# Conditioned tanh RNN, state-space block, LSTM and low-rank adapted linear layer

A Trainium2 kernel in Tile, and a series of changes to it. Each change is traced through the code, then its result is given.

`do_pass(c)` runs four stages over 32-step chunks: the tanh RNN for chunk c + 2, the state-space block for c + 1, the LSTM for c and the adapted output layer for c - 1. Passes -2 to 0 fill this pipeline and do the weight preparation listed in `early`; a `For_i` of twelve unrolled passes covers 1 to 24, and seven passes follow. Within each of the 32 slots, jobs are called at the places "pe", "gap" and "end", and `early` jobs run just before "end". PSUM holds one accumulator for the RNN, two for the LSTM, two `fill` slots and one slot each for `pb`, `po` and `ada`. `layer` serves in turn as staging for `Wh2`, for the adapter's weights and for the four adapted matrices, and Tile derives the semaphores from the order of these accesses.

## The inputs

The reference program's inputs, by name, type and shape:

~~~text
x: float32 [4, 1024, 512]
cond_1024: float32 [4, 512]
L0_cond_Wx: float32 [512, 512]
L0_cond_Wh: float32 [512, 512]
L0_cond_b: float32 [512]
L1_cond_conv_b: float32 [512]
L1_cond_Wp: float32 [512, 128]
L1_cond_bp: float32 [128]
L1_cond_Ws: float32 [512, 64]
L1_cond_bs: float32 [64]
L1_cond_A_log: float32 [64]
L1_cond_dt_log: float32 [64]
L1_cond_Wo: float32 [64, 512]
L1_cond_bo: float32 [512]
L2_cond_Wx: float32 [512, 2048]
L2_cond_Wh: float32 [512, 2048]
L2_cond_b: float32 [2048]
L3_cond_base_layer: float32 [512, 512]
L3_cond_w1: float32 [512, 512]
L3_cond_b1: float32 [512]
L3_cond_w2: float32 [512, 8192]
L3_cond_b2: float32 [8192]
L3_cond_ln_g: float32 [512]
L3_cond_ln_b: float32 [512]
~~~

## The kernel

This version passes the check below.

~~~python
from contextlib import ExitStack
import concourse.bass as bass
import concourse.tile as tile
from concourse import mybir
from concourse._compat import with_exitstack
from concourse.masks import make_identity
F32 = mybir.dt.float32
BF16 = mybir.dt.bfloat16
AF = mybir.ActivationFunctionType
ALU = mybir.AluOpType
PSUM = bass.MemoryType.PSUM
P = 128
B, T, D = 4, 1024, 512
KC = D // P
TC = 32
NCHUNK = T // TC
TOK = TC * B
TG = 8
CT = 32
TAPS = B
NG = 4 * KC
NS = 64
RANK = 8
WR = 2
W2_BUFS = 4
NP = 3
EPS = 1e-5
XBUFS = 3
UNROLL = 12
LOOPED = 25
SERIES = [1.0 / (2 * n + 1) for n in range(1, 8)]
@with_exitstack
def cond_resid_kernel(ctx: ExitStack, tc: tile.TileContext, a: dict, out: bass.AP):
    nc = tc.nc
    ctx.enter_context(tc.manual_schedule())
    const = ctx.enter_context(tc.tile_pool(name="const", bufs=1))
    state = ctx.enter_context(tc.tile_pool(name="state", bufs=1))
    work = ctx.enter_context(tc.tile_pool(name="work", bufs=1))
    small = ctx.enter_context(tc.tile_pool(name="small", bufs=2))
    psum = ctx.enter_context(tc.tile_pool(name="psum", bufs=1, space=PSUM))
    def load(pool, name, shape, src, eng):
        t = pool.tile(shape, F32, name=name, tag=name)
        eng.dma_start(out=t, in_=src)
        return t
    def quads(eng, dst, src):
        for j in range(4):
            eng.dma_start(out=dst[CT * j : CT * (j + 1)], in_=src[j])
    def load_rows(pool, name, src, n, eng):
        t = pool.tile([P, KC, n], F32, name=name, tag=name)
        quads(eng, t, src.rearrange("(j c q) n -> j q c n", j=4, c=KC))
        return t
    def load_vec(pool, name, src, m, eng):
        t = pool.tile([P, m, KC], F32, name=name, tag=name)
        quads(eng, t, src)
        return t
    xin = [state.tile([P, KC, TC, B], F32, name=f"xin{i}", tag=f"xin{i}") for i in range(XBUFS)]
    xw0 = [state.tile([P, KC, TC, B], F32, name=f"xw0{i}", tag=f"xw0{i}") for i in range(2)]
    h0 = [state.tile([P, KC, TC, B], F32, name=f"h0{i}", tag=f"h0{i}") for i in range(2)]
    x2 = [state.tile([P, KC, TC, B], F32, name=f"x2{i}", tag=f"x2{i}") for i in range(2)]
    xw2 = [state.tile([P, 4, KC, TC, B], F32, name=f"xw2{i}", tag=f"xw2{i}") for i in range(2)]
    h2 = [state.tile([P, KC, TC, NP, B], F32, name=f"h2{i}", tag=f"h2{i}") for i in range(2)]
    def turns(n, name, shape):
        return [state.tile(shape, F32, name=f"{name}{i}", tag=f"{name}{i}") for i in range(n)]
    tt2 = [turns(2, f"tt2{m}", [P, 4, 2, B + CT]) for m in range(2)]
    gc = [turns(4, f"gc{m}", [P, 5, 2, B]) for m in range(2)]
    prod = [turns(2, f"prod{m}", [P, 2, 2, B]) for m in range(2)]
    th2 = [turns(4, f"th2{m}", [P, 2, B]) for m in range(2)]
    tt0 = turns(1, "tt0", [P, KC, CT])
    pre0 = turns(2, "pre0", [P, KC, B])
    x1 = state.tile([P, KC, 3 + TC, B], F32, name="x1", tag="x1")
    s1 = state.tile([NS, B], F32, name="s1", tag="s1")
    def load_x(c, src):
        quads(nc.sync, xin[c % XBUFS].rearrange("p c t b -> p c (t b)"),
              src.rearrange("(c q) (j n) -> j q c n", c=KC, j=4))
    columns = lambda name: a[name].rearrange("(c q) j -> j q c", c=KC).unsqueeze(2)
    b0 = load_vec(const, "b0", a["b0"].rearrange("j (c q) -> j q c", q=CT).unsqueeze(2), 1, nc.scalar)
    condT = const.tile([P, KC, B], F32, name="condT", tag="condT")
    quads(nc.scalar, condT, a["condT"].rearrange("(c q) j b -> j q c b", c=KC))
    load_x(0, a["xT"][0])
    wx0 = load_rows(const, "wx0", a["Wx0"], D, nc.sync)
    wh0 = load_rows(const, "wh0", a["Wh0"], D, nc.scalar)
    prep_ctx = ExitStack()
    prep = prep_ctx.enter_context(tc.tile_pool(name="prep", bufs=1))
    vec = const.tile([P, 4], F32, name="vec", tag="vec")
    nc.gpsimd.dma_start(out=vec[:NS, 0:1], in_=a["vec"][:, 0:1])
    nc.gpsimd.dma_start(out=vec[NS:, 0:1], in_=a["vec"][:, 1:2])
    nc.gpsimd.dma_start(out=vec[:NS, 1:4], in_=a["vec"][:, 2:5])
    ln_g = load_vec(prep, "ln_g", columns("ln_gT"), 1, nc.gpsimd)
    ln_b = load_vec(prep, "ln_b", columns("ln_bT"), 1, nc.gpsimd)
    bm1 = load(prep, "bm1", [P, KC], a["bm1T"], nc.gpsimd)
    bm2 = load(prep, "bm2", [P, 2, KC, RANK], a["bm2T"], nc.gpsimd)
    conv_b = load_vec(const, "conv_b", columns("conv_bT"), 1, nc.gpsimd)
    bo = load_vec(const, "bo", a["bo"].rearrange("j (c q) -> j q c", q=CT).unsqueeze(2), 1, nc.gpsimd)
    b2 = const.tile([P, 4, KC], F32, name="b2", tag="b2")
    for g in range(4):
        quads(nc.gpsimd, b2[:, g], a["b2"].rearrange("(g j) (c q) -> g j q c", g=4, q=CT)[g])
    load_x(1, a["xT"][1])
    load_x(2, a["xT"][2])
    layer = const.tile([P, B, KC, D], F32, name="layer", tag="layer")
    for c in (1, 0, 2, 3):
        quads(nc.sync, layer[:, c], a["Wh2"].rearrange("(j c q) (g n) -> j c q g n", j=4, c=KC, g=4)[:, c])
    wh2 = [const.tile([P, KC, 4 * D], BF16, name=f"wh2{i}", tag=f"wh2{i}") for i in range(NP)]
    wp = const.tile([P, TAPS, KC, 2 * NS], F32, name="wp", tag="wp")
    quads(nc.sync, wp[:, TAPS - 1], a["Wp"].rearrange("(j c q) n -> j q c n", j=4, c=KC))
    ws = load_rows(const, "ws", a["Ws"], NS, nc.sync)
    wo = load(const, "wo", [NS, D], a["Wo"], nc.sync)
    wx2 = load_rows(const, "wx2", a["Wx2"], 4 * D, nc.sync)
    w1 = layer[:, 1]
    base = layer[:, B - 1]
    w2 = {}
    def load_w2(j):
        n = j % W2_BUFS
        w = layer[:, 2 * (n // 2), 2 * (n % 2) : 2 * (n % 2) + 2].rearrange("p a n -> p (a n)")
        w2[j] = w.rearrange("p (r k n) -> p r k n", r=WR, k=KC)
        nc.sync.dma_start(out=w, in_=a["w2T"][j])
    NW2 = 2 * KC * RANK // WR
    def load_late():
        quads(nc.sync, w1, a["w1"].rearrange("(j c q) n -> j q c n", j=4, c=KC))
        for j in range(W2_BUFS):
            load_w2(j)
        quads(nc.sync, base, a["base"].rearrange("(j c q) n -> j q c n", j=4, c=KC))
    def upper(x):
        return x.bitcast(BF16)[..., 1::2]
    def split(h, n):
        nc.vector.tensor_tensor(h[:, :, n], h[:, :, n - 1], upper(h[:, :, n - 1]), ALU.subtract)
    ident = const.tile([P, P], F32, name="ident", tag="ident")
    make_identity(nc, ident)
    for h in h0:
        nc.vector.memset(h[:, :, TC - 1, :], 0.0)
    nc.vector.tensor_copy(h0[1][:, :, TC - 1, :], condT)
    nc.vector.tensor_scalar(h2[1][:, :, TC - 1, 0, :], condT, 2.0, None, ALU.mult)
    for n in range(1, NP):
        split(h2[1][:, :, TC - 1], n)
    for m in range(2):
        nc.vector.memset(gc[m][0][:, 4], 0.0)
    nc.vector.memset(x1[:, :, 0:3, :], 0.0)
    nc.vector.memset(s1, 0.0)
    acc0 = psum.tile([P, P], F32, name="acc0", tag="acc0")
    acc2 = [psum.tile([P, 2 * P], F32, name=f"acc2{i}", tag=f"acc2{i}") for i in range(2)]
    for t in (acc0, *acc2):
        nc.vector.memset(t, 0.0)
    def softplus_parts(dst, z, n, tag, cut=1):
        def tmp(what):
            return small.tile([NS, n], F32, name=f"{tag}{what}", tag=f"{tag}{what}", bufs=1)
        e, u, w, p = (tmp(x) for x in "euwp")
        v = nc.vector
        jobs = [
            lambda: v.scalar_tensor_tensor(e, z, -1.0, z, ALU.mult, ALU.min),
            lambda: nc.scalar.activation(e, e, AF.Exp),
            lambda: v.tensor_scalar(u, e, 2.0, None, ALU.add),
        ]
        for q in range(cut):
            cols = slice(q * n // cut, (q + 1) * n // cut)
            jobs.append(lambda cols=cols: v.reciprocal(u[:, cols], u[:, cols]))
        jobs += [
            lambda: v.tensor_mul(u, u, e),
            lambda: v.tensor_mul(w, u, u),
            lambda: v.tensor_scalar(p, w, 2.0 * SERIES[-1], None, ALU.mult),
        ]
        for s in SERIES[-2::-1]:
            jobs.append(lambda s=s: v.scalar_tensor_tensor(p, p, 2.0 * s, w, ALU.add, ALU.mult))
        jobs += [
            lambda: v.scalar_tensor_tensor(p, p, 2.0, u, ALU.add, ALU.mult),
            lambda: v.scalar_tensor_tensor(dst, z, 0.0, p, ALU.max, ALU.add),
        ]
        return jobs
    sp = const.tile([NS, 2], F32, name="sp", tag="sp")
    dt = sp[:, 1:2]
    dec1 = const.tile([NS, 1], F32, name="dec1", tag="dec1")
    decay = const.tile([NS, TC], F32, name="decay", tag="decay")
    def prepare_decay():
        for f in softplus_parts(sp, vec[:NS, 2:4], 2, "p"):
            f()
        nc.vector.tensor_mul(dec1, sp[:, 0:1], dt)
        nc.vector.tensor_scalar(dec1, dec1, -1.0, 1.0, ALU.mult, ALU.add)
        nc.vector.tensor_copy(decay, dec1.to_broadcast([NS, TC]))
    def fold_conv():
        whole = wp[:, TAPS - 1]
        ps = bank("pp", [P, 1])
        for k in range(KC):
            nc.tensor.matmul(ps, whole[:, k], conv_b[:, 0, k : k + 1], start=(k == 0), stop=(k == KC - 1))
        nc.vector.tensor_add(vec[:, 0:1], vec[:, 0:1], ps)
        for tap in range(TAPS):
            for k in range(KC):
                nc.gpsimd.tensor_scalar(wp[:, tap, k], whole[:, k], condT[:, k, tap : tap + 1], None, ALU.mult)
    b2s = const.tile([P, 4, KC], F32, name="b2s", tag="b2s")
    def scale_b2():
        nc.vector.tensor_scalar(b2s[:, 0:3], b2[:, 0:3], 0.5, None, ALU.mult)
        nc.vector.tensor_copy(b2s[:, 3], b2[:, 3])
    def split_wh2(k, g):
        w, scale, cols = layer[:, k, g], 0.5 if g == 3 else 0.25, slice(g * D, (g + 1) * D)
        part = [x[:, k, cols] for x in wh2]
        left = xw2[1][:, 2 + g % 2].rearrange("p c t b -> p (c t b)")
        def first():
            nc.scalar.activation(part[0], upper(w), AF.Copy, scale=scale)
            nc.vector.scalar_tensor_tensor(left, w, scale, part[0], ALU.mult, ALU.subtract)
        def second():
            nc.scalar.copy(part[1], upper(left))
            nc.vector.tensor_tensor(part[2], left, part[1], ALU.subtract)
        return first, second
    def bank(name, shape, tag="fill", bufs=2):
        return psum.tile(shape, F32, name=name, tag=tag, bufs=bufs)
    def tiled(dst, columns, x, first=True, final=True, tiles=4):
        for j in range(tiles):
            nc.tensor.matmul(dst[CT * j : CT * (j + 1)], columns(j), x, start=first, stop=final)
    def project0(c, m):
        ps = bank("proj0", [P, TOK])
        def mm():
            for k in range(KC):
                tiled(
                    ps, lambda j: wx0[:, k, P * j + CT * m : P * j + CT * (m + 1)], xin[c % XBUFS][:, k],
                    k == 0, k == KC - 1,
                )
        def end():
            nc.scalar.activation(
                xw0[c % 2][:, m].rearrange("p t b -> p (t b)"), ps, AF.Identity, bias=b0[:, 0, m : m + 1]
            )
        return mm, end
    def input_mm(c, n, k, ps):
        tok = x2[c % 2][:, k, TG * n : TG * (n + 1), :].rearrange("p t b -> p (t b)")
        w = wx2[:, k].rearrange("p (g j n) -> p j g n", g=4, j=4)
        for j in range(4):
            nc.tensor.matmul(ps[CT * j : CT * (j + 1), :], tok, w[:, j], start=(k == 0), stop=(k == KC - 1))
    def input_turn(c, n, g, ps):
        nc.vector.transpose(
            xw2[c % 2][:, g : g + 2, :, TG * n : TG * (n + 1), :].rearrange("p g c t b -> p (g c) (t b)"),
            ps[:, g * P : (g + 2) * P],
        )
    def input_bias(c, n, g, m):
        x = xw2[c % 2][:, g, m, TG * n : TG * (n + 2), :]
        nc.scalar.activation(x, x, AF.Identity, bias=b2s[:, g, m : m + 1], scale=1.0 if g == 3 else 0.5)
    def rnn_mm(c, t):
        h = h0[c % 2] if t else h0[(c - 1) % 2]
        for k in range(KC):
            for j in range(4):
                nc.tensor.matmul(
                    acc0[CT * j : CT * j + B, :],
                    h[:, k, (t - 1) % TC, :], wh0[:, k, j * P : (j + 1) * P],
                    start=(k == 0), stop=(k == KC - 1),
                )
    def rnn_pre(c, t):
        tt, pre = tt0[0], pre0[t % 2]
        nc.vector.transpose(tt.rearrange("p c b -> p (c b)"), acc0)
        nc.vector.tensor_add(pre, xw0[c % 2][:, :, t, :], tt[:, :, :B])
    def rnn_h(c, t):
        nc.scalar.activation(h0[c % 2][:, :, t, :], pre0[t % 2], AF.Tanh)
    def lstm_mm(c, t, kh, mh, ks=(0, 1)):
        h = h2[c % 2] if t else h2[(c - 1) % 2]
        for k in (2 * kh + x for x in ks):
            parts = upper(h[:, k, (t - 1) % TC].rearrange("p s b -> p (s b)"))
            for n in range(NP):
                w = wh2[n][:, k].rearrange("p (g n) -> p g n", g=4)
                for j in range(4):
                    n0 = P * j + 2 * CT * mh
                    nc.tensor.matmul(
                        acc2[mh][CT * j : CT * j + NP * B, :], parts, w[:, :, n0 : n0 + 2 * CT],
                        start=(k == 0 and n == 0), stop=(k == KC - 1 and n == NP - 1),
                    )
    def lstm_input(c, t, m):
        nc.scalar.copy(tt2[m][t % 2][:, :, :, :B], xw2[c % 2][:, :, 2 * m : 2 * m + 2, t, :])
    class Half:
        def __init__(self, c, t, m):
            self.m, self.tt, self.gc, self.th = m, tt2[m][t % 2], gc[m][t % 4], th2[m][t % 4]
            self.prod, self.c = prod[m][t % 2], gc[m][(t + 1) % 4][:, 4]
            self.out = h2[c % 2][:, 2 * m : 2 * m + 2, t]
        def transpose(self):
            nc.vector.transpose(
                self.tt[:, :, :, B:].rearrange("p g c b -> p (g c) b"), acc2[self.m]
            )
        def sum(self):
            nc.vector.tensor_reduce(
                self.gc[:, :4].rearrange("p g c b -> p (g c) b"),
                self.tt[:, :, :, : (1 + NP) * B].rearrange("p g c (s b) -> p (g c) b s", b=B),
                axis=mybir.AxisListType.X, op=ALU.add,
            )
        def gates(self):
            nc.scalar.activation(self.gc[:, :4], self.gc[:, :4], AF.Tanh)
        def products(self):
            nc.vector.scalar_tensor_tensor(
                self.prod, self.gc[:, 0:2], 1.0, self.gc[:, 3:5], ALU.add, ALU.mult
            )
        def cell(self):
            nc.vector.scalar_tensor_tensor(
                self.c, self.prod[:, 1], 0.5, self.prod[:, 0], ALU.mult, ALU.add
            )
        def tanh(self):
            nc.scalar.activation(self.th, self.c, AF.Tanh, scale=0.5)
        def h(self):
            nc.vector.scalar_tensor_tensor(
                self.out[:, :, 0], self.gc[:, 2], 1.0, self.th, ALU.add, ALU.mult
            )
        def split(self, n):
            split(self.out, n)
    def ssm_jobs(c):
        x, h, po = xin[c % XBUFS], h0[c % 2], {}
        v, act = nc.vector, nc.scalar
        def sm(name):
            return small.tile([NS, TOK], F32, name=name, tag=name, bufs=1)
        jobs = [
            (m // 2, ("gap", "end")[m % 2], lambda m=m: v.tensor_add(x1[:, m, 3:, :], x[:, m], h[:, m]))
            for m in range(KC)
        ]
        pb = bank("pb", [P, 2, TOK], tag="pb", bufs=1)
        def taps(k):
            for tap in range(TAPS):
                tiled(
                    pb[:, 0, :], lambda j: wp[:, tap, k, CT * j : CT * (j + 1)], x1[:, k, tap : tap + TC, :],
                    tap == 0 and k == 0, tap == TAPS - 1 and k == KC - 1,
                )
        def skip():
            for k in range(KC):
                tiled(
                    pb[:, 1, :], lambda j: ws[:, k, CT * j : CT * (j + 1)], x1[:, k, 3:, :],
                    k == 0, k == KC - 1, tiles=NS // CT,
                )
        cg, z, e, u, w, p = (sm(n) for n in ("cg", "z", "e", "u", "w", "p"))
        bt, vv, y = z, e, w
        v3, y3 = (t.rearrange("p (t b) -> p t b", b=B) for t in (vv, y))
        y_last = y3[:, TC - 1, :]
        jobs += [(1 + k, "pe", lambda k=k: taps(k)) for k in range(KC)]
        jobs.append((5, "pe", skip))
        def turn(n):
            cols = slice(n * TOK // 4, (n + 1) * TOK // 4)
            v.reciprocal(u[:, cols], u[:, cols])
        jobs += [
            (4, "end", lambda: act.activation(z, pb[:NS, 0, :], AF.Identity, bias=vec[:NS, 0:1])),
            (4, "end", lambda: act.activation(e, pb[:NS, 0, :], AF.Abs, bias=vec[:NS, 0:1])),
            (5, "end", lambda: act.activation(e, e, AF.Exp, scale=-1.0)),
            (5, "end", lambda: act.activation(u, e, AF.Copy, bias=2.0)),
            (6, "end", lambda: act.activation(cg, pb[NS:, 0, :], AF.Tanh, bias=vec[NS:, 0:1])),
            (7, "end", lambda: v.tensor_mul(u, u, e)),
            (7, "end", lambda: v.tensor_mul(w, u, u)),
            (7, "end", lambda: act.activation(p, w, AF.Copy, scale=2.0 * SERIES[-1])),
            (12, "end", lambda: act.copy(s1, y_last)),
        ]
        chain = [lambda q=q: v.scalar_tensor_tensor(p, p, 2.0 * q, w, ALU.add, ALU.mult) for q in SERIES[-2::-1]]
        chain += [
            lambda: v.scalar_tensor_tensor(p, p, 2.0, u, ALU.add, ALU.mult),
            lambda: v.scalar_tensor_tensor(bt, z, 0.0, p, ALU.max, ALU.add),
            lambda: v.scalar_tensor_tensor(vv, pb[:NS, 1, :], vec[:NS, 1:2], bt, ALU.add, ALU.mult),
        ]
        for b in range(B):
            chain.append(lambda b=b: v.tensor_tensor_scan(
                y3[:, :, b], decay, v3[:, :, b], s1[:, b : b + 1], ALU.mult, ALU.add
            ))
        chain += [
            lambda: v.scalar_tensor_tensor(y, y, dt, cg, ALU.mult, ALU.mult),
        ]
        place = lambda n: ("gap", "end", "end")[n % 3]
        jobs += [(6 + n // 3, place(n), lambda n=n: turn(n)) for n in range(4)]
        jobs += [(8 + n // 3, place(n), f) for n, f in enumerate(chain)]
        def out_mm():
            po[0] = bank("ssm_out", [P, KC, TOK], tag="po", bufs=1)
            for m in range(KC):
                tiled(po[0][:, m, :], lambda j: wo[:, P * j + CT * m : P * j + CT * (m + 1)], y)
        def x2_end(m):
            v.scalar_tensor_tensor(
                x2[c % 2][:, m].rearrange("p t b -> p (t b)"), po[0][:, m, :], bo[:, 0, m : m + 1],
                x1[:, m, 3:, :].rearrange("p t b -> p (t b)"), ALU.add, ALU.add,
            )
        jobs += [
            (13, "pe", out_mm),
            *((13 + m // 2, "end", lambda m=m: x2_end(m)) for m in range(KC)),
            (14, "end", lambda: act.copy(x1[:, :, 0:3, :], x1[:, :, TC : TC + 3, :])),
        ]
        return jobs
    hid = prep.tile([P, KC, B], F32, name="hid", tag="hid")
    xab = xw2[1][:, 0:2].rearrange("p g c t b -> p (g c t b)").rearrange(
        "p (h b r) -> p h b r", b=B, r=32
    )
    nc.gpsimd.memset(xab, 0.0)
    xr = w1.rearrange("p k (a r n) -> p (k a) r n", a=2, n=P // 2).rearrange(
        "p (h d) r n -> p h d r n", h=2
    )
    raw = [work.tile([P, D], F32, name=f"raw{i}", tag=x) for i, x in enumerate(("x3", "x4"))]
    for r in raw:
        nc.gpsimd.memset(r, 0.0)
    def adapt_norm():
        nc.vector.tensor_copy(
            xab[:, :, :, :RANK],
            bm2.rearrange("p h k r -> p (h k) r").unsqueeze(2).to_broadcast([P, 2 * KC, B, RANK]),
        )
        ones = xw2[1][:, 2, 0].rearrange("p t b -> p (t b)")
        nc.vector.memset(ones, 1.0 / D)
        ps = bank("pp", [P, KC, B])
        for k in range(KC):
            nc.tensor.matmul(ps[:, 0, :], ones, condT[:, k, :], start=(k == 0), stop=(k == KC - 1))
        mean = prep.tile([P, B], F32, name="mean", tag="mean")
        nc.vector.tensor_copy(mean, ps[:, 0, :])
        xc = prep.tile([P, KC, B], F32, name="xc", tag="xc")
        nc.vector.tensor_tensor(
            xc, condT, mean.unsqueeze(1).to_broadcast([P, KC, B]), ALU.subtract
        )
        sq = prep.tile([P, KC, B], F32, name="sq", tag="sq")
        nc.vector.tensor_mul(sq, xc, xc)
        ps = bank("pp", [P, KC, B])
        for k in range(KC):
            nc.tensor.matmul(ps[:, 0, :], ones, sq[:, k, :], start=(k == 0), stop=(k == KC - 1))
        rstd = prep.tile([P, B], F32, name="rstd", tag="rstd")
        nc.vector.tensor_scalar(rstd, ps[:, 0, :], EPS, None, ALU.add)
        nc.scalar.activation(rstd, rstd, AF.Sqrt)
        nc.vector.reciprocal(rstd, rstd)
        ae = prep.tile([P, KC, B], F32, name="ae", tag="ae")
        nc.vector.tensor_mul(ae, xc, rstd.unsqueeze(1).to_broadcast([P, KC, B]))
        for k in range(KC):
            nc.vector.tensor_scalar(
                ae[:, k], ae[:, k], ln_g[:, 0, k : k + 1], ln_b[:, 0, k : k + 1], ALU.mult, ALU.add
            )
        return ae
    def adapt_hidden():
        ae = adapt_norm()
        ps = bank("pp", [P, P])
        nc.vector.memset(ps, 0.0)
        for k in range(KC):
            w = w1[:, k].rearrange("p (m j q) -> p j m q", j=4, q=CT)
            for j in range(4):
                nc.tensor.matmul(
                    ps[CT * j : CT * j + B, :], ae[:, k, :], w[:, j],
                    start=(k == 0), stop=(k == KC - 1),
                )
        tt = prep.tile([P, KC, CT], F32, name="tth", tag="tth")
        nc.vector.transpose(tt.rearrange("p c b -> p (c b)"), ps)
        nc.vector.tensor_add(hid, tt[:, :, :B], bm1.unsqueeze(2).to_broadcast([P, KC, B]))
        nc.scalar.activation(hid, hid, AF.Gelu)
    def adapt_w2(j):
        half, hd, rg = j // (KC * RANK // WR), j // (RANK // WR) % KC, j % (RANK // WR)
        ps = bank("pp", [P, P // 2])
        for k in range(KC):
            for t in range(4):
                n0 = P // 2 * (t % 2)
                nc.tensor.matmul(
                    ps[CT * t : CT * t + B, :], hid[:, k, :], w2[j][:, t // 2, k, n0 : n0 + P // 2],
                    start=(k == 0), stop=(k == KC - 1),
                )
        for t in range(4):
            nc.vector.tensor_copy(xr[CT * t : CT * t + B, half, hd, rg], ps[CT * t : CT * t + B, :])
        if j + W2_BUFS < NW2:
            load_w2(j + W2_BUFS)
    def adapt_gather(half):
        for t in range(4):
            for g in range(RANK // WR):
                nc.gpsimd.dma_start(
                    out=raw[half].rearrange("(b r) n -> b r n", r=32)[:, WR * g + t // 2].rearrange(
                        "b (d h n) -> b h d n", d=KC, h=2
                    )[:, t % 2],
                    in_=xr[CT * t : CT * t + B, half, :, g],
                )
    xt = [prep.tile([P, D], F32, name=f"xt{i}", tag=f"xt{i}") for i in range(2)]
    turned = [xt[0].rearrange("p (c j q) -> p j c q", j=4, q=CT), xt[1].rearrange("p (j c q) -> p j c q", j=4, q=CT)]
    plain = lambda x: x.rearrange("p (j c q) -> p j c q", j=4, q=CT)
    def adapt_bias(half):
        pt = bank("pt", [P, D])
        for k in range(KC):
            nc.tensor.transpose(
                pt[:, k * P : (k + 1) * P], xab[:, half * KC + k].rearrange("p b r -> p (b r)"), ident
            )
        nc.vector.tensor_copy(turned[half], plain(pt))
    def adapt_sum(half):
        nc.vector.tensor_add(turned[half], turned[half], plain(raw[half]))
    def adapt_layer(b, k):
        r = slice(32 * b, 32 * b + RANK)
        pl = bank("pl", [P, D])
        nc.tensor.matmul(pl, xt[0][r, k * P : (k + 1) * P], xt[1][r], start=True, stop=True)
        nc.vector.tensor_add(layer[:, b, k, :], base[:, k, :], pl)
    def base_identity():
        for c in range(KC):
            for j in range(4):
                n0 = P * j + CT * c
                q = slice(CT * j, CT * (j + 1))
                nc.vector.scalar_tensor_tensor(
                    base[q, c, n0 : n0 + CT], ident[q, q], 2.0, base[q, c, n0 : n0 + CT],
                    ALU.mult, ALU.add,
                )
    early = {(-2, 0): [scale_b2], (-2, 30): [fold_conv], (-1, 0): [adapt_hidden], (0, 0): [base_identity]}
    def at(c, t, f):
        early.setdefault((c, t), []).append(f)
    late = None
    for n in range(4 * KC):
        first, second = split_wh2((1, 0, 2, 3)[n // 4], n % 4)
        t = 4 + 3 * n // 2
        if late:
            at(-2, t, late)
        at(-2, t, first)
        late = second
    at(-2, 29, late)
    at(-2, 30, load_late)
    for j in range(NW2):
        half = j // (NW2 // 2)
        c, t = (-1, 2 * j + 1) if half == 0 else (0, j - NW2 // 2)
        at(c, t, lambda j=j: adapt_w2(j))
        if j % (NW2 // 2) == NW2 // 2 - 1:
            at(c, t, lambda half=half: adapt_gather(half))
    for half in range(2):
        at(-1, 2 + 2 * half, lambda half=half: adapt_bias(half))
        at(0, 19, lambda half=half: adapt_sum(half))
    for b in range(B):
        for k in range(KC):
            at(0, 20 + (b * KC + k) * 3 // 4, lambda b=b, k=k: adapt_layer(b, k))
    def adapt_jobs(c, dst):
        x3 = work.tile([P, KC, B, TC], F32, name="x3", tag="x3")
        ps = bank("ada", [P, D], tag="ada", bufs=1)
        def add(m):
            nc.vector.scalar_tensor_tensor(
                x3[:, m].rearrange("p b t -> p t b"), h2[c % 2][:, m, :, 0], 0.5, x2[c % 2][:, m],
                ALU.mult, ALU.add,
            )
        def mm(k):
            for b in range(B):
                nc.tensor.matmul(
                    ps[TC * b : TC * (b + 1), :], x3[:, k, b, :], layer[:, b, k, :],
                    start=(k == 0), stop=(k == KC - 1),
                )
        def end():
            x4 = work.tile([P, D], F32, name="x4", tag="x4")
            nc.scalar.copy(x4, ps)
            for b in range(B):
                nc.sync.dma_start(out=dst(b), in_=x4[TC * b : TC * (b + 1), :])
        jobs = [(2 + m, "end", lambda m=m: add(m)) for m in range(KC)]
        jobs += [(6 + k, "pe", lambda k=k: mm(k)) for k in range(KC)]
        return jobs + [(5 + KC, "end", end)]
    def input_jobs(c):
        jobs = []
        for n in range(TC // TG):
            ps = bank("proj2", [P, D], tag=("po", "ada")[n % 2], bufs=1)
            t = 15 + KC * n
            jobs += [(t + k, "pe", lambda n=n, k=k, ps=ps: input_mm(c, n, k, ps)) for k in range(KC)]
            jobs += [
                (t + KC - 1 + g // 2, "end", lambda n=n, g=g, ps=ps: input_turn(c, n, g, ps)) for g in (0, 2)
            ]
        jobs += [
            (23 + (KC * g + m) // 2, "end", lambda g=g, m=m: input_bias(c, 0, g, m))
            for g in range(4) for m in range(KC)
        ]
        return jobs
    def late_jobs(c):
        return [
            ((KC * g + m) // 2, "end", lambda g=g, m=m: input_bias(c, 2, g, m))
            for g in range(4) for m in range(KC)
        ]
    def do_pass(c, src=None, dst=None, lstm=True, rnn=True, ssm=True, late=True, last=False):
        jobs = []
        if dst is not None:
            jobs += adapt_jobs(c - 1, dst)
        if ssm:
            jobs += ssm_jobs(c + 1)
        if src is not None:
            jobs.append((2, "end", lambda: load_x(c + 4, src)))
        if rnn and c + 3 < NCHUNK:
            for m in range(KC):
                mm, end = project0(c + 3, m)
                jobs += [((0, 10, 11, 12)[m], "pe", mm), ((0, 10, 11, 12)[m], "end", end)]
        if ssm:
            jobs += input_jobs(c + 1)
        if late:
            jobs += late_jobs(c)
        def do(t, place):
            for slot, where, f in jobs:
                if (slot, where) == (t, place):
                    f()
        for t in range(TC):
            if lstm:
                A, Bh = Half(c, t, 0), Half(c, t, 1)
                lstm_mm(c, t, 0, 0)
                lstm_mm(c, t, 0, 1, (0,))
                lstm_mm(c, t, 1, 0)
                lstm_mm(c, t, 0, 1, (1,))
                lstm_mm(c, t, 1, 1)
            do(t, "pe")
            if rnn:
                rnn_mm(c + 2, t)
            if lstm:
                A.transpose()
                A.sum()
                Bh.transpose()
                A.gates()
                A.products()
                A.cell()
                Bh.sum()
                A.tanh()
                A.h()
                A.split(1)
                Bh.gates()
                Bh.products()
                A.split(2)
                Bh.cell()
            do(t, "gap")
            if lstm:
                if not (last and t == TC - 1):
                    for m in range(2):
                        lstm_input(c if t + 1 < TC else c + 1, (t + 1) % TC, m)
                Bh.tanh()
                Bh.h()
                Bh.split(1)
                Bh.split(2)
            if rnn:
                rnn_pre(c + 2, t)
                rnn_h(c + 2, t)
            for f in early.pop((c, t), ()) if dst is None else ():
                f()
            do(t, "end")
    for m in range(KC):
        mm, end = project0(0, m)
        mm()
        end()
    prepare_decay()
    do_pass(-2, lstm=False, ssm=False, late=False)
    do_pass(-1, src=a["xT"][3], lstm=False, late=False)
    for m in range(2):
        lstm_input(0, 0, m)
    do_pass(0, src=a["xT"][4])
    assert not early
    prep_ctx.close()
    def dst(c):
        return lambda b: out[b, bass.ds(c * TC, TC), :]
    with tc.For_i(1, LOOPED, UNROLL) as i:
        for u in range(UNROLL):
            do_pass(
                1 + u, src=a["xT"][bass.ds(i + (u + 4), 1)].rearrange("c p n -> (c p) n"),
                dst=dst(i + (u - 1)),
            )
    for c in range(LOOPED, NCHUNK):
        do_pass(
            c, src=a["xT"][c + 4] if c + 4 < NCHUNK else None, dst=dst(c - 1), rnn=c + 2 < NCHUNK,
            ssm=c + 1 < NCHUNK, last=c + 1 == NCHUNK,
        )
    for _, _, f in adapt_jobs(NCHUNK - 1, dst(NCHUNK - 1)):
        f()
def kernel(**inputs):
    import concourse.bacc as _bacc
    import numpy as _np
    from concourse.bass_utils import run_bass_kernel_spmd as _run
    src = {k: _np.asarray(v) for k, v in inputs.items()}
    def chunks(v):
        return v.reshape(KC, P).T
    x = src["x"].reshape(B, NCHUNK, TC, KC, P)
    w2 = src["L3_cond_w2"].reshape(KC, P, 2, KC, P, RANK // WR, WR)
    bm2 = src["L3_cond_b2"].reshape(2, KC, P, RANK)
    vec = [
        src["L1_cond_bp"][:NS], src["L1_cond_bp"][NS:], src["L1_cond_bs"],
        src["L1_cond_A_log"], src["L1_cond_dt_log"],
    ]
    laid = {
        "xT": x.transpose(1, 4, 3, 2, 0).reshape(NCHUNK, P, KC * TOK),
        "condT": src["cond_1024"].reshape(B, KC, P).transpose(2, 1, 0),
        "Wx0": src["L0_cond_Wx"],
        "Wh0": src["L0_cond_Wh"],
        "b0": src["L0_cond_b"].reshape(KC, P),
        "conv_bT": chunks(src["L1_cond_conv_b"]),
        "Wp": src["L1_cond_Wp"],
        "Ws": src["L1_cond_Ws"],
        "Wo": src["L1_cond_Wo"],
        "vec": _np.stack(vec, axis=1),
        "bo": src["L1_cond_bo"].reshape(KC, P),
        "Wx2": src["L2_cond_Wx"],
        "Wh2": src["L2_cond_Wh"],
        "b2": src["L2_cond_b"].reshape(NG, P),
        "base": src["L3_cond_base_layer"],
        "w1": src["L3_cond_w1"],
        "bm1T": chunks(src["L3_cond_b1"]),
        "w2T": w2.transpose(2, 3, 5, 1, 6, 0, 4).reshape(2 * KC * RANK // WR, P, WR * KC * P),
        "bm2T": bm2.transpose(2, 0, 1, 3),
        "ln_gT": chunks(src["L3_cond_ln_g"]),
        "ln_bT": chunks(src["L3_cond_ln_b"]),
    }
    nc = _bacc.Bacc("TRN2", target_bir_lowering=False, num_devices=1)
    arrays, args = {}, {}
    for name, v in laid.items():
        v = _np.ascontiguousarray(v)
        arrays[f"in_{name}_dram"] = v
        args[name] = nc.dram_tensor(
            f"in_{name}_dram", v.shape, mybir.dt.from_np(v.dtype), kind="ExternalInput"
        ).ap()
    out = nc.dram_tensor("out_0_dram", (B, T, D), F32, kind="ExternalOutput").ap()
    with tile.TileContext(nc) as tc:
        cond_resid_kernel(tc, args, out)
    r = _run(nc, [arrays], core_ids=[0])
    return r.results[0]["out_0_dram"]
~~~

## The check

Each version is built for the chip and then run in the instruction-level simulator with its race detector on. The run must end, and the outputs must be finite and agree with the reference within bounds. A version can fail by a data race (a PSUM bank conflict among them), a semaphore race, a deadlock, NaN or inf, wrong values, a read of memory that it has not written, or a refusal by the build. The simulator fills memory that was never written with NaN and refuses most reads of bytes that still belong to an earlier tile. Tile gives a tile its slot at its first write; tiles of one tag take their slots in the order in which the code first writes them, while other ready work may be reordered; a deadlock over slots is found when the kernel is built.

## Change 1, to the kernel above

~~~diff
--- before.py
+++ after.py
@@ -521,7 +521,7 @@
     def input_jobs(c):
         jobs = []
         for n in range(TC // TG):
-            ps = bank("proj2", [P, D], tag=("po", "ada")[n % 2], bufs=1)
+            ps = bank("proj2", [P, D])
             t = 15 + KC * n
             jobs += [(t + k, "pe", lambda n=n, k=k, ps=ps: input_mm(c, n, k, ps)) for k in range(KC)]
             jobs += [
~~~

The change places the four `proj2` tiles of `input_jobs` in the `fill` tag with its two slots, instead of alternating between the `po` and `ada` tags. Two things are to be checked: whether every `pl` tile of `adapt_layer` in pass 0 can get a `fill` slot without waiting on a later `input_turn`, and whether each `proj2` tile in the looped passes finds a slot free of `proj0`.

In pass 0, `input_mm` first writes its four tiles at "pe" of slots 15, 19, 23 and 27, and each is last read at "end" of 19, 23, 27 and 31. Two `adapt_layer` calls run in `early` of slot 23, when n = 1 and n = 2 hold both `fill` slots, so the first place is at fault. `proj0` lives only inside slots 0, 10, 11 and 12, so the second place holds.

Pass -1 comes earlier and also runs `input_jobs(0)`; there `adapt_w2(j)` stands at slot 2j + 1. Tile n = 0 holds a slot from 15. At "pe" of 19, n = 1 takes the other, which `adapt_w2(8)` gave back at 17.

Then `adapt_w2(9)` needs a slot for `pp`. Tile n = 0 is freed by `input_turn` with g = 2 at "end" of 19. As the name `tc.manual_schedule()` suggests, VectorE's work is kept in code order here, so that transpose stands behind the four `tensor_copy` calls that read `pp`. They wait for the matmul, and the matmul waits for the slot. Tile n = 1 is freed only at slot 23, so the circle is closed.

Verdict: it deadlocks.

Result: the version deadlocked.

~~~text
DeadlockException: Deadlock detected!
Tile pp_2011 (needed by I-2012, InstMatmult from kernel.py::431) is waiting for a slot of tag 'fill' of pool 'psum' (bufs=2); all of that tag's slots are held by proj2_1149, proj2_1150.
If the tiles on a line above must be live at the same time, raise bufs= for their tag or give some of them another tag.
  line 674, in kernel: with tile.TileContext(nc) as tc:
~~~

## Change 2, to the kernel above

~~~diff
--- before.py
+++ after.py
@@ -375,12 +375,13 @@
     raw = [work.tile([P, D], F32, name=f"raw{i}", tag=x) for i, x in enumerate(("x3", "x4"))]
     for r in raw:
         nc.gpsimd.memset(r, 0.0)
+    ae = prep.tile([P, KC, B], F32, name="ae", tag="ae")
     def adapt_norm():
         nc.vector.tensor_copy(
             xab[:, :, :, :RANK],
             bm2.rearrange("p h k r -> p (h k) r").unsqueeze(2).to_broadcast([P, 2 * KC, B, RANK]),
         )
-        ones = xw2[1][:, 2, 0].rearrange("p t b -> p (t b)")
+        ones = xw2[0][:, 0, 0].rearrange("p t b -> p (t b)")
         nc.vector.memset(ones, 1.0 / D)
         ps = bank("pp", [P, KC, B])
         for k in range(KC):
@@ -471,7 +472,10 @@
                     base[q, c, n0 : n0 + CT], ident[q, q], 2.0, base[q, c, n0 : n0 + CT],
                     ALU.mult, ALU.add,
                 )
-    early = {(-2, 0): [scale_b2], (-2, 30): [fold_conv], (-1, 0): [adapt_hidden], (0, 0): [base_identity]}
+    early = {
+        (-2, 0): [scale_b2], (-2, 24): [fold_conv], (-2, 31): [adapt_norm], (-1, 7): [adapt_hidden],
+        (0, 2): [base_identity],
+    }
     def at(c, t, f):
         early.setdefault((c, t), []).append(f)
     late = None
@@ -484,18 +488,15 @@
         late = second
     at(-2, 29, late)
     at(-2, 30, load_late)
-    for j in range(NW2):
-        half = j // (NW2 // 2)
-        c, t = (-1, 2 * j + 1) if half == 0 else (0, j - NW2 // 2)
-        at(c, t, lambda j=j: adapt_w2(j))
-        if j % (NW2 // 2) == NW2 // 2 - 1:
-            at(c, t, lambda half=half: adapt_gather(half))
     for half in range(2):
-        at(-1, 2 + 2 * half, lambda half=half: adapt_bias(half))
-        at(0, 19, lambda half=half: adapt_sum(half))
+        at(-1, 1 + half, lambda half=half: adapt_bias(half))
+        for j in range(NW2 // 2):
+            at(0, 8 * half + j // 2, lambda j=j + half * NW2 // 2: adapt_w2(j))
+        at(0, 8 * half + 7, lambda half=half: adapt_gather(half))
+        at(0, 20, lambda half=half: adapt_sum(half))
     for b in range(B):
         for k in range(KC):
-            at(0, 20 + (b * KC + k) * 3 // 4, lambda b=b, k=k: adapt_layer(b, k))
+            at(0, 21 + (b * KC + k) * 5 // 8, lambda b=b, k=k: adapt_layer(b, k))
     def adapt_jobs(c, dst):
         x3 = work.tile([P, KC, B, TC], F32, name="x3", tag="x3")
         ps = bank("ada", [P, D], tag="ada", bufs=1)
~~~

The change reschedules the preamble's adapter work, calls `adapt_norm` on its own at (-2, 31), moves `ones` to `xw2[0]` and declares an outer `ae` tile. Two things are to be checked: whether the `ae` and `xab` that `adapt_hidden` and `adapt_bias` read are written before each read, and whether every `w2` and `xr` access inside `layer` precedes the `adapt_layer` write over it.

`adapt_hidden` at (-1, 7) starts with `ae = adapt_norm()`, and `adapt_norm` binds its own `ae`, filled by `tensor_mul` and four `tensor_scalar` calls before the matmuls read it. The outer `ae` is never written, so it takes no slot of that tag. `xab` is zeroed in the preamble and gets its `RANK` columns at (-2, 31); `adapt_bias` reads it at (-1, 1) and (-1, 2). The second call at slot 7 writes the same values. `ones` in `xw2[0]` is set before each use, and `input_turn` first overwrites it at slot 18 of pass -1. Every read follows its write.

`w1`, in `layer[:, 1]`, is last read by `adapt_hidden`, before `adapt_w2` writes `xr` over it in slots 0 to 15 of pass 0. `w2` occupies `layer[:, 0]` and `layer[:, 2]` and is last read at slot 15. The second `adapt_gather` follows in that slot's list. `adapt_layer` begins at slot 21, after `adapt_sum` at 20, and b = 3 overwrites `base` last. Tile orders each write after these earlier accesses.

Verdict: it passes the check.

Result: the version passed the check.

## Change 3, to the kernel above

~~~diff
--- before.py
+++ after.py
@@ -603,8 +603,8 @@
         mm()
         end()
     prepare_decay()
-    do_pass(-2, lstm=False, ssm=False, late=False)
-    do_pass(-1, src=a["xT"][3], lstm=False, late=False)
+    do_pass(-2, lstm=False, ssm=False)
+    do_pass(-1, src=a["xT"][3], lstm=False)
     for m in range(2):
         lstm_input(0, 0, m)
     do_pass(0, src=a["xT"][4])
@@ -630,6 +630,9 @@
     import numpy as _np
     from concourse.bass_utils import run_bass_kernel_spmd as _run
     src = {k: _np.asarray(v) for k, v in inputs.items()}
+    def permuted(w):
+        n = w.shape[0]
+        return w.reshape(n, -1, 4, KC, CT).transpose(0, 1, 3, 2, 4).reshape(n, -1)
     def chunks(v):
         return v.reshape(KC, P).T
     x = src["x"].reshape(B, NCHUNK, TC, KC, P)
~~~

The change lets passes -2 and -1 run `late_jobs`, which both skipped before, and adds a host function `permuted` that nothing calls. Two things are to be checked: whether `xab` in `xw2[1]` still holds the values `adapt_norm` wrote when `adapt_bias` transposes it, and whether every element of `xw2[0]` that `input_bias` reads in pass -2 has been written by then.

In pass -1, `c % 2` is 1, so `input_bias(-1, 2, g, m)` rewrites `xw2[1][:, g, m, 16:32, :]` in place. `xab` is `xw2[1][:, 0:2]`, filled by `adapt_norm` at (-1, 0). Group 0 is rewritten at "end" of slots 0 and 1, before `adapt_bias(0)` at slot 2; group 1 at slots 2 and 3, before `adapt_bias(1)` at slot 4. Steps 16 to 31 of each 128-wide block are the rows of batches 2 and 3, so `xab` no longer holds its values. This is a real fault, but a later one.

In pass -2, `c % 2` is 0. `late_jobs(-2)` puts `input_bias` for g = 0, m = 0 and m = 1 at "end" of slot 0, and its activation reads `xw2[0]`. Apart from `input_bias` itself, that tile's first writer is `input_turn(0, 0, 0, ps)`, at slot 18 of pass -1; `ssm=False` keeps `input_jobs` out of pass -2.

The first such activation therefore reads memory that nothing has written. On a chip this read alone would do no harm, because chunk 0's `input_turn` calls replace all of `xw2[0]` before the LSTM uses it.

Verdict: it reads memory that it has not written, or goes out of bounds.

Result: the version read memory that it had not written, or went out of bounds.

~~~text
RuntimeError: Attempt to read data for sbuf tensor xw20_81 (id: 15) accessed memory that's uninitialized
~~~

## Change 4, to the kernel above

~~~diff
--- before.py
+++ after.py
@@ -309,9 +309,8 @@
                 )
         def skip():
             for k in range(KC):
-                tiled(
-                    pb[:, 1, :], lambda j: ws[:, k, CT * j : CT * (j + 1)], x1[:, k, 3:, :],
-                    k == 0, k == KC - 1, tiles=NS // CT,
+                nc.tensor.matmul(
+                    pb[:NS, 1, :], ws[:, k], x1[:, k, 3:, :], start=(k == 0), stop=(k == KC - 1)
                 )
         cg, z, e, u, w, p = (sm(n) for n in ("cg", "z", "e", "u", "w", "p"))
         bt, vv, y = z, e, w
~~~

The change computes the `ws` projection in `skip` with one 64-column matmul per `k` instead of two 32-column tiles. Two things are to be checked: whether the wider matmul puts the same sums on the same partitions of `pb[:NS, 1, :]`, and whether its `start` flag clears written-bits in that bank only when no `taps` accumulation into `pb[:, 0, :]` is still open.

The two tiles read columns `CT * j : CT * (j + 1)` of `ws[:, k]` for j = 0 and 1 and wrote partitions of the same numbers, so column i landed on partition i. The new matmul takes all 64 columns of `ws[:, k]` in order and writes `pb[:NS, 1, :]`, so column i again lands on partition i. The moving operand `x1[:, k, 3:, :]` and the four values of `k` are the same, and so are the sums.

`pb` is `[P, 2, TOK]` in fp32, 1 KiB per partition, so both halves lie in one bank. The Trainium skill's page "PSUM — Partial Sum Buffer" says that a starting matmul clears the bits, not the data, of that bank over the quadrants it writes. Here these are partitions 0 to 63.

`taps` runs at "pe" of slots 1 to 4 and ends its group at tap 3, k 3; `skip` runs at "pe" of slot 5. Matmuls complete in program order, so no `taps` sum is open. The data in `pb[:, 0, :]` stays readable, and k = 1 to 3 add onto the bits that k = 0 set.

Verdict: it passes the check.

Result: the version passed the check.

## Change 5, on top of change 2

~~~diff
--- before.py
+++ after.py
@@ -375,13 +375,12 @@
     raw = [work.tile([P, D], F32, name=f"raw{i}", tag=x) for i, x in enumerate(("x3", "x4"))]
     for r in raw:
         nc.gpsimd.memset(r, 0.0)
-    ae = prep.tile([P, KC, B], F32, name="ae", tag="ae")
     def adapt_norm():
         nc.vector.tensor_copy(
             xab[:, :, :, :RANK],
             bm2.rearrange("p h k r -> p (h k) r").unsqueeze(2).to_broadcast([P, 2 * KC, B, RANK]),
         )
-        ones = xw2[0][:, 0, 0].rearrange("p t b -> p (t b)")
+        ones = xw2[1][:, 2, 0].rearrange("p t b -> p (t b)")
         nc.vector.memset(ones, 1.0 / D)
         ps = bank("pp", [P, KC, B])
         for k in range(KC):
~~~

The change removes the outer `ae` tile and moves `ones` in `adapt_norm` from `xw2[0]` back to `xw2[1][:, 2, 0]`. Two things are to be checked: whether `split_wh2` has finished with `left` in that part of `xw2[1]` before `ones` is set at (-2, 31), and whether `adapt_hidden` still gets a written `ae` from its own call of `adapt_norm`.

`split_wh2` uses `xw2[1][:, 2 + g % 2]` as `left`, so group 2 is used for g = 0 and 2. The last such item is n = 14: its `first` is at slot 4 + 42 // 2 = 25 and its `second` at slot 26 of pass -2. Item n = 15 uses group 3 and ends at slot 29. The `memset` of `ones` at (-2, 31) comes after all of these, and Tile orders it behind the reads of `left`. `ones` lies outside `xab`, which is groups 0 and 1. Until the second call at (-1, 7) nothing else writes group 2 of `xw2[1]`; `input_turn` first does so at slot 19 of pass 0.

`adapt_norm` assigns `ae = prep.tile(...)` inside itself, so the removed outer name was neither read nor written. Its call at (-2, 31) makes an `ae` whose last access is its own `tensor_scalar`, which leaves the single slot of tag `ae` free. `adapt_hidden` at (-1, 7) calls `adapt_norm()` again and binds the result. That tile is filled by `tensor_mul` and four `tensor_scalar` calls before the sixteen matmuls read it.

Verdict: it passes the check.

Result: the version passed the check.
